# A change to a kernel

A Trainium2 kernel in raw Bass. Each change is traced through the code before it is run; then its result is given, and at the end why.

## The inputs

The reference program's inputs, by name, type and shape:

~~~text
L0_attn_x: float32 [4, 1024, 512]
L0_attn_wq: float32 [512, 512]
L0_attn_wk: float32 [512, 512]
L0_attn_wv: float32 [512, 512]
L0_attn_wo: float32 [512, 512]
L0_attn_bo: float32 [512]
L0_ffn_W1: float32 [2048, 512]
L0_ffn_b1: float32 [2048]
L0_ffn_W2: float32 [512, 2048]
L0_ffn_b2: float32 [512]
L1_attn_Wq: float32 [512, 512]
L1_attn_bq: float32 [512]
L1_attn_Wk: float32 [512, 512]
L1_attn_bk: float32 [512]
L1_attn_Wv: float32 [512, 512]
L1_attn_bv: float32 [512]
L1_attn_Wo: float32 [512, 512]
L1_attn_bo: float32 [512]
L1_ffn_W0: float32 [2048, 512]
L1_ffn_bias0: float32 [2048]
L1_ffn_W1: float32 [512, 2048]
L1_ffn_bias1: float32 [512]
~~~

## The kernel

This version passes the check below. Parts that the changes do not touch are left out, as marked.

~~~python
from contextlib import ExitStack
import numpy as np
import concourse.bass as bass
from concourse import mybir
F32 = mybir.dt.float32
F32R = mybir.dt.float32r
F16 = mybir.dt.float16
ALU = mybir.AluOpType
ACT = mybir.ActivationFunctionType
AX = mybir.AxisListType
P = 128
BATCH, SEQ, D, HID = 4, 1024, 512, 2048
# ... lines 13 to 16 left out
CH = 512
NCH = BATCH * SEQ // CH
# ... lines 19 to 45 left out
def split_loader(nc, ctx, name, stage, jobs):
# ... lines 47 to 50 left out
    def load(sp, first=0, last=len(jobs)):
# ... lines 52 to 59 left out
    def split_lo(dve, first=0, last=len(jobs)):
        for n, (_, hi, lo) in list(enumerate(jobs))[first:last]:
            dve.wait_ge(hi_done, n + 1)
            dve.tensor_tensor(lo, stage[:, n % slots, :], f32(hi), ALU.subtract).then_inc(lo_done, 1)
    return load, split_hi, split_lo, lo_done, len(jobs)
def batches(eng, body):
    with eng.Fori(0, BATCH - 1) as b:
        body(b, False)
    body(BATCH - 1, True)
# ... lines 69 to 84 left out
def phase_qkv0(nc, psum, ident, x, wq, wk, wv, q_dram, k_dram, v_dram, ffn_w, w_max):
    OUTS = 2 * GROUPS + CT
    with Phase(nc) as ctx:
# ... lines 88 to 98 left out
        piece_max = sb("p1_piece_max", [P, 2, BATCH], F32)
        jobs = [job for n, w in enumerate((wq, wk, wv)) for job in halves(w, w_hi[:, n, :, :], w_lo[:, n, :, :])]
        stage_v = stage[:, :, :]
        load_w, split_hi, split_lo, w_done, n_w = split_loader(nc, ctx, "p1_w", stage_v, jobs)
# ... lines 103 to 116 left out
        raw_v = [w.rearrange("(q k p) n -> q p k n", q=BATCH, p=P) for w in ffn_w]
        with nc.Block() as block:
# ... lines 119 to 135 left out
            def _(sp):
                load_w(sp)
                with sp.Fori(0, BATCH) as b:
# ... lines 139 to 149 left out
                for k in range(4):
                    sp.wait_ge(qk_stored[k], 1 + 16 * 4 * BATCH)
                for t in range(CT):
                    sp.wait_ge(v_stored[t], 1 + 16 * 2 * BATCH)
            @block.tensor
            def _(pe):
# ... lines 156 to 164 left out
                def body(b, last):
                    for c in range(2):
                        pe.wait_ge(xt_lo, 2 + 8 * b + 4 * c + 4)
                        for o in range(OUTS):
                            pe.wait_ge(w_done, n_w if o >= 2 * GROUPS else 2 * (o % 2) + 2)
                            if o < 2:
                                pe.wait_ge(qk_lo, 16 * b + 8 * c + 7 + o)
                            elif o < 6:
# ... lines 173 to 218 left out
            def _(dve):
# ... lines 220 to 227 left out
                split_lo(dve)
# ... lines 229 to 240 left out
                dve.wait_ge(piece_done, 2 + 2 * BATCH)
                dve.tensor_reduce(w_max[:, :], piece_max[:, :, :], AX.X, ALU.max).then_inc(piece_done, 1)
def phase_attention(nc, psum, ident, q_dram, k_dram, v_dram, o_dram, ffn_w, w_max, tern, kept):
    NU = BATCH * GROUPS
# ... lines 245 to 252 left out
    with Phase(nc) as ctx:
# ... lines 254 to 321 left out
        with nc.Block() as block:
# ... lines 323 to 412 left out
            def _(pe):
# ... lines 414 to 453 left out
                def second_pass(i, last):
                    before = None
                    for s in range(2):
                        u = 2 * i + s
                        entries = [] if last and s == 1 else list(range(S_PER_GROUP))
                        for step, (c, j) in enumerate(KEY_STEPS):
                            for quarter in range(4):
# ... lines 461 to 463 left out
                                elif before:
# ... lines 465 to 577 left out
class LayerNorm:
    FROM = 2 * CT
    def __init__(self, nc, ctx, name):
        sem = lambda k: ctx.semaphore(f"{name}_{k}")
        self.stats = ctx.enter_context(nc.sbuf_tensor(f"{name}_stats", [P, CT, 6], F32))
        self.meanvar = ctx.enter_context(nc.sbuf_tensor(f"{name}_meanvar", [P, CT, 2], F32))
        self.vareps = ctx.enter_context(nc.sbuf_tensor(f"{name}_vareps", [P, CT], F32))
        self.rstd = ctx.enter_context(nc.sbuf_tensor(f"{name}_rstd", [P, CT], F32))
        self.power = ctx.enter_context(nc.sbuf_tensor(f"{name}_power", [P, CT], F32))
        self.summed, self.got_stats, self.got_mean = sem("summed"), sem("got_stats"), sem("got_mean")
        self.passed = sem("passed")
        self.ready, self.eps_added, self.got_rstd, self.normed = sem("ready"), sem("eps_added"), sem("got_rstd"), sem("normed")
    def setup(self, pool):
        pool.memset(self.power[:, :], -0.5).then_inc(self.ready, 1)
        pool.wait_ge(self.ready, 1)
    def pool_part(self, pool, n):
        pool.wait_ge(self.got_mean, n * CT + CT)
        pool.sem_inc(self.passed, 1)
        pool.tensor_scalar(self.vareps[:, :], self.meanvar[:, :, 1], LN_EPS, None, ALU.add).then_inc(self.eps_added, 1)
        pool.wait_ge(self.eps_added, n + 1)
        pool.tensor_tensor(self.rstd[:, :], self.vareps[:, :], self.power[:, :], ALU.pow).then_inc(self.got_rstd, 1)
    def vector_part(self, dve, n, src, dst):
        self.find_statistics(dve, n, src)
        self.normalize_tiles(dve, n, src, dst)
    def find_statistics(self, dve, n, src):
        for t in range(CT):
            dve.wait_ge(self.summed, self.FROM + n * CT + t + 1)
            dve.bn_stats(self.stats[:, t, :], src(t)).then_inc(self.got_stats, 1)
        dve.wait_ge(self.got_stats, n * CT + CT)
        dve.sem_inc(self.passed, 1)
        for t in range(CT):
            dve.bn_aggr(self.meanvar[:, t, :], self.stats[:, t, :]).then_inc(self.got_mean, 1)
    def normalize_tiles(self, dve, n, src, dst):
        dve.wait_ge(self.got_rstd, n + 1)
        for t in range(CT):
            dve.tensor_scalar(dst(t), src(t), self.meanvar[:, t, 0:1], self.rstd[:, t:t + 1],
                              ALU.subtract, ALU.mult).then_inc(self.normed, 1)
def rows(vec):
    return vec.rearrange("(o n) -> o n", o=1).to_broadcast([P, vec.shape[0]])
def phase_out0(nc, psum, x, wo, bo, o_dram, x1_dram, tern, kept, alpha, next_x1):
    NT = tern.shape[2]
    PIECES = 4
    with Phase(nc) as ctx:
        sb = lambda n, s, d: ctx.enter_context(nc.sbuf_tensor(n, s, d))
        sem = ctx.semaphore
        stage = sb("p3_stage", [P, 2, KT * D // 2], F32)
        w_hi = sb("p3_w_hi", [P, KT, D], F32R)
        w_lo = sb("p3_w_lo", [P, KT, D], F32R)
        o_in = sb("p3_o", [P, 2, GROUPS, CH], F32)
        o_hi = sb("p3_o_hi", [P, 2, GROUPS, CH], F32R)
        o_lo = sb("p3_o_lo", [P, 2, GROUPS, CH], F32R)
        xs = sb("p3_x", [P, 2, CT, D], F32)
        x1 = sb("p3_x1", [P, 2, CT, D], F32)
        bias = sb("p3_bias", [P, D], F32)
        squares = sb("p3_squares", [P, NT // PIECES], F16)
        counts = sb("p3_counts", [P, 2, PIECES], F32)
        totals = sb("p3_totals", [P, 4], F32)
        totals_all = sb("p3_totals_all", [P, 4], F32)
        per_count = sb("p3_per_count", [P, 2], F32)
        load_w, split_hi, split_lo, w_done, n_w = split_loader(nc, ctx, "p3_w", stage[:, :, :], halves(wo, w_hi[:, :, :], w_lo[:, :, :]))
        ln = LayerNorm(nc, ctx, "p3_ln")
        banks = Banks(nc, ctx, "p3_bank", psum, 0, 8, 2 * CT)
        bias_loaded, next_loaded = sem("p3_bias_loaded"), sem("p3_next_loaded")
        o_loaded = [sem(f"p3_o_loaded{c}") for c in range(2)]
        x_loaded = [sem(f"p3_x_loaded{c}") for c in range(2)]
        o_hi_done, o_lo_done = sem("p3_o_hi_done"), sem("p3_o_lo_done")
        x_biased = sem("p3_x_biased")
        stored = [sem(f"p3_stored{c}", 1) for c in range(2)]
        counted, reduced, alpha_step = sem("p3_counted"), sem("p3_reduced"), sem("p3_alpha_step")
        x_v = x.rearrange("b (c t p) d -> b c p t d", c=2, p=P)
        def load_o(eng, b, c):
            src = o_dram[bass.ds(4 * b, GROUPS), :, c * CH:(c + 1) * CH].rearrange("g p t -> p g t")
            eng.dma_start(o_in[:, c, :, :], src).then_inc(o_loaded[c], 16)
        with nc.Block() as block:
            @block.sync
            def _(sp):
                load_w(sp)
                sp.wait_ge(o_loaded[0], 16)
                sp.dma_start(bias[:, :], rows(bo)).then_inc(bias_loaded, 16)
                for c in range(2):
                    sp.dma_start(xs[:, c, :, :], x_v[0, c]).then_inc(x_loaded[c], 16)
                def body(b, last):
                    for c in range(2):
# ... lines 661 to 671 stand in the diff
            @block.gpsimd
            def _(pool):
                ln.setup(pool)
                pool.wait_ge(bias_loaded, 16)
                def add_bias(b, c):
                    pool.wait_ge(x_loaded[c], 16 * b + 16)
                    pool.tensor_tensor(xs[:, c, :, :], xs[:, c, :, :], bias[:, None, :].to_broadcast([P, CT, D]), ALU.add).then_inc(x_biased, 1)
                for c in range(2):
                    add_bias(0, c)
                def body(b, last):
                    for c in range(2):
                        ln.pool_part(pool, 2 * b + c)
                        if not last:
                            add_bias(b + 1, c)
                batches(pool, body)
                pool.wait_ge(counted, 2 * PIECES + 2)
                pool.partition_all_reduce(totals_all[:, :], totals[:, :], P, bass.bass_isa.ReduceOp.add).then_inc(reduced, 1)
            @block.scalar
            def _(act):
                load_o(act, 0, 0)
                split_hi(act)
                load_o(act, 0, 1)
                def body(b, last):
                    for c in range(2):
                        act.wait_ge(o_loaded[c], 16 * b + 16)
                        banks.wait_filled(act, CT * c + CT - 1, b)
                        act.activation(o_hi[:, c, :, :], o_in[:, c, :, :], ACT.Copy).then_inc(o_hi_done, 1)
                        if not last:
                            act.wait_ge(o_lo_done, 2 * b + c + 1)
                            load_o(act, b + 1, c)
                batches(act, body)
            @block.tensor
            def _(pe):
                pe.wait_ge(w_done, n_w)
                def body(b, last):
                    for c in range(2):
                        pe.wait_ge(o_lo_done, 2 * b + c + 1)
                        for t in range(CT):
                            m = CT * c + t
                            tok = slice(t * P, (t + 1) * P)
                            pe.wait_ge(ln.summed, 8 * b + m + 1)
                            banks.fill(partials(pe, banks.bank(m), [
                                (o[:, c, k, tok], w[:, k, :]) for k in range(KT)
                                for o, w in ((o_hi, w_hi), (o_lo, w_hi), (o_hi, w_lo))]), m)
                batches(pe, body)
            @block.vector
            def _(dve):
                def count(n):
                    for q in range(PIECES):
                        part = f32(tern[:, n, q * NT // PIECES:(q + 1) * NT // PIECES])
                        if n + q > 0:
                            dve.wait_ge(counted, PIECES * n + q)
                        dve.tensor_tensor_reduce(squares[:, :], part, part, 1.0, 0.0, ALU.mult, ALU.add,
                                                 counts[:, n, q:q + 1]).then_inc(counted, 1)
                def o_split(b, c):
                    dve.wait_ge(o_hi_done, 2 * b + c + 1)
                    dve.tensor_tensor(o_lo[:, c, :, :], o_in[:, c, :, :], f32(o_hi[:, c, :, :]), ALU.subtract).then_inc(o_lo_done, 1)
                dve.sem_inc(ln.summed, ln.FROM)
                count(0)
                split_lo(dve)
                o_split(0, 0)
                count(1)
                o_split(0, 1)
                dve.wait_ge(counted, 2 * PIECES)
                dve.tensor_reduce(totals[:, 0:2], kept[:, :, :, :].rearrange("p n i k -> p n (i k)"), AX.X, ALU.add).then_inc(counted, 1)
                dve.tensor_reduce(totals[:, 2:4], counts[:, :, :], AX.X, ALU.add).then_inc(counted, 1)
                def body(b, last):
                    for c in range(2):
                        dve.wait_ge(x_biased, 2 * b + c + 1)
                        dve.wait_ge(stored[c], 1 + 16 * b)
                        for t in range(CT):
                            m = CT * c + t
                            banks.wait_full(dve, b, m)
                            dve.tensor_tensor(x1[:, c, t, :], banks.bank(m), xs[:, c, t, :], ALU.add).then_inc(ln.summed, 1)
                        tile = lambda t: x1[:, c, t, :]
                        ln.find_statistics(dve, 2 * b + c, tile)
                        if not last:
                            o_split(b + 1, c)
                        ln.normalize_tiles(dve, 2 * b + c, tile, tile)
                batches(dve, body)
# ... lines 752 to 757 left out
def phase_ffn0(nc, psum, ident, tern, alpha, b1, b2, x1, x1_dram, y_dram, y_max):
    with Phase(nc) as ctx:
# ... lines 760 to 782 left out
        with nc.Block() as block:
            @block.sync
            def _(sp):
                sp.dma_start(b1c[:, :], b1).then_inc(bias_loaded, 16)
                sp.dma_start(b2r[:, :], rows(b2)).then_inc(bias_loaded, 16)
                def load_x(b, c):
                    for k in range(2):
                        T.wait_filled(sp, k, 4 * b + 2 * c)
                    sp.dma_start(x1[:, :, :], x1_dram[2 * b + c].rearrange("(t p) d -> p t d", p=P)).then_inc(x_loaded, 16)
# ... lines 792 to 834 left out
            def _(pe):
# ... lines 836 to 852 left out
                def body(b, last):
# ... lines 854 to 867 left out
                    for c in range(2):
                        for t in range(HT):
                            if t < HT - 1:
                                hidden(b, c, t + 1)
                            elif not (c and last):
# ... lines 873 to 909 left out
def phase_linear_attention(nc, psum, ident, y_max, y_dram, x1_dram, wq, wk, wv, wo, bq, bk, bv, bo, decay_row, decay_col, residual, x3_dram, next_x3):
    TT = SEQ // P
    EXT = P + HPG
    with Phase(nc) as ctx:
        sb = lambda n, s, d: ctx.enter_context(nc.sbuf_tensor(n, s, d))
        sem = ctx.semaphore
        w_hi = sb("p5_w_hi", [P, 4, KT, D], F32R)
        w_lo = sb("p5_w_lo", [P, 4, KT, D], F32R)
# ... lines 918 to 922 left out
        qT = sb("p5_qT", [P, GROUPS, SEQ], F32)
# ... lines 924 to 935 left out
        load_w, split_hi, split_lo, w_done, n_w = split_loader(
            nc, ctx, "p5_w", qT[:, :, :], [job for n, w in enumerate((wq, wk, wv, wo)) for job in halves(w, w_hi[:, n, :, :], w_lo[:, n, :, :])])
        ln_a = LayerNorm(nc, ctx, "p5_ln_a")
        ln_b = LayerNorm(nc, ctx, "p5_ln_b")
        A = Banks(nc, ctx, "p5_abank", psum, 0, 4, 4 + 2 * TT + 4 * KT)
        B = Banks(nc, ctx, "p5_bbank", psum, 4, 4, 2 * (GROUPS + 2 * CT) + TT)
        a_x = lambda c, k: KT * c + k
        a_kv = lambda g: 2 * KT + g
        a_o = lambda t, half: 2 * KT + GROUPS + 2 * t + half
        a_oT = lambda c, k: 2 * KT + GROUPS + 2 * TT + KT * c + k
        b_q = lambda c, g: 3 * CT * c + g
        b_k = lambda c, t: 3 * CT * c + CT + t
        b_v = lambda c, t: 3 * CT * c + 2 * CT + t
        b_out = lambda t: 6 * CT + t
        built, consts_loaded = sem("p5_built"), sem("p5_consts_loaded")
        y_loaded = [sem(f"p5_y_loaded{c}") for c in range(2)]
        x1_loaded = sem("p5_x1_loaded")
        max_all, quant_ready = sem("p5_max_all"), sem("p5_quant_ready")
        rounding = sem("p5_rounding")
        t_hi, t_lo = sem("p5_t_hi"), sem("p5_t_lo", 1)
        q_relu, q_done = sem("p5_q_relu"), sem("p5_q_done")
        k_biased, k_done = sem("p5_k_biased"), sem("p5_k_done")
        v_done, kv_done = sem("p5_v_done"), sem("p5_kv_done")
        den_eps, den_inv, o_done = sem("p5_den_eps"), sem("p5_den_inv"), sem("p5_o_done")
        x2_biased, next_loaded = sem("p5_x2_biased"), sem("p5_next_loaded")
        passed = sem("p5_passed")
        residual_stored = [sem(f"p5_residual_stored{c}") for c in range(2)]
        residual_loaded = [sem(f"p5_residual_loaded{c}") for c in range(2)]
        x3_stored = [sem(f"p5_x3_stored{c}", 1) for c in range(2)]
        tok = lambda t: slice(t * P, (t + 1) * P)
        by_tile = lambda ap: ap.rearrange("p (t d) -> p t d", t=CT)
        tiles = lambda ap: ap.rearrange("(t p) d -> p t d", p=P)
        chunk = lambda ap, c: ap[:, CT * c:CT * c + CT, :]
        def load_y(eng, b, c):
            eng.dma_start(by_tile(ys[:, c, :]), tiles(y_dram[2 * b + c])).then_inc(y_loaded[c], 16)
        def load_x1(eng, b, c):
            eng.dma_start(by_tile(x1[:, :]), tiles(x1_dram[2 * b + c])).then_inc(x1_loaded, 16)
        with nc.Block() as block:
            @block.sync
            def _(sp):
                load_y(sp, 0, 0)
                load_x1(sp, 0, 0)
                load_y(sp, 0, 1)
                load_w(sp)
                sp.dma_start(bq_c[:, :], bq).then_inc(consts_loaded, 16)
                for n, vec in enumerate((bk, bv, bo)):
                    sp.dma_start(bias[:, n, :], rows(vec)).then_inc(consts_loaded, 16)
                sp.dma_start(dec_r[:, :], rows(decay_row)).then_inc(consts_loaded, 16)
                sp.dma_start(dec_c[:, :], decay_col).then_inc(consts_loaded, 16)
                sp.wait_ge(ln_a.summed, ln_a.FROM + CT)
                load_x1(sp, 0, 1)
                def body(b, last):
                    for c in range(2):
                        sp.wait_ge(x2_biased, 2 * b + c + 1)
                        sp.dma_start(tiles(residual[2 * b + c]), chunk(x2, c)).then_inc(residual_stored[c], 16)
                    for c in range(2):
                        sp.wait_ge(residual_stored[c], 16 * b + 16)
                        sp.sem_inc(passed, 1)
                        sp.wait_ge(t_lo, 1 + 16 * b + 8 + 4 * c + 4)
                        sp.sem_inc(passed, 1)
                        sp.dma_start(chunk(ks, c), tiles(residual[2 * b + c])).then_inc(residual_loaded[c], 16)
                    if last:
                        sp.wait_ge(x3_stored[0], 1 + 16 * b)
                        sp.dma_start(by_tile(next_x3[:, :]), tiles(x3_dram[0])).then_inc(next_loaded, 16)
                    for c in range(2):
                        sp.wait_ge(ln_b.normed, 8 * b + 4 * c + 4)
                        sp.dma_start(tiles(x3_dram[2 * b + c]), chunk(ks, c)).then_inc(x3_stored[c], 16)
                batches(sp, body)
                for c in range(2):
                    sp.wait_ge(x3_stored[c], 1 + 16 * BATCH)
                sp.wait_ge(next_loaded, 16)
            @block.gpsimd
            def _(pool):
                def build(n, ins):
                    ins.then_inc(built, 1)
                    pool.wait_ge(built, n)
                build(1, pool.memset(same_head[:, :], 0.0))
                for g in range(HPG):
                    build(2 + 2 * g, pool.memset(same_head[g * HD:(g + 1) * HD, g * HD:(g + 1) * HD], 1.0))
                    build(3 + 2 * g, pool.memset(same_head[g * HD:(g + 1) * HD, P + g:P + g + 1], 1.0))
                build(10, pool.memset(vs[:, :, :, P:P + 2], 1.0))
# ... lines 1017 to 1025 stand in the diff
                        pool.wait_ge(t_lo, 1 + 16 * b + 4 * c + 4)
                        part = chunk(x2, c)
                        pool.tensor_tensor(part, part, bias[:, 2:3, :].to_broadcast([P, CT, D]), ALU.add).then_inc(x2_biased, 1)
                    add_bias(0)
                    for c in range(2):
                        for g in range(GROUPS):
                            n = GROUPS * c + g
                            q = qT[:, g, c * CH:(c + 1) * CH]
                            pool.wait_ge(q_relu, 8 * b + n + 1)
                            pool.tensor_tensor(q, q, dec_r[:, c * CH:(c + 1) * CH], ALU.mult).then_inc(q_done, 1)
                        if c == 0:
                            add_bias(1)
                        for t in range(CT * c, CT * c + CT):
                            pool.wait_ge(k_biased, 8 * b + t + 1)
                            pool.sem_inc(ln_a.passed, 1)
                            pool.tensor_scalar(ks[:, t, :], ks[:, t, :], 0.0, dec_c[:, t:t + 1], ALU.max, ALU.mult).then_inc(k_done, 1)
                        if not last:
                            ln_a.pool_part(pool, 2 * b + 2 + c)
                    for c in range(2):
                        ln_b.pool_part(pool, 2 * b + c)
                batches(pool, body)
            @block.scalar
            def _(act):
                split_hi(act)
                act.wait_ge(consts_loaded, 16 * 6)
                def part_hi(b, c, entry):
                    for k in range(KT):
# ... lines 1053 to 1058 stand in the diff
                        for c in range(2):
                            load_y(act, b + 1, c)
                        load_x1(act, b + 1, 0)
                    for c in range(2):
                        if c == 1:
                            part_hi(b, 1, a_x)
                        if c == 1 and not last:
                            act.wait_ge(ln_a.summed, ln_a.FROM + 8 * b + 12)
                            load_x1(act, b + 1, 1)
                        for g in range(GROUPS):
                            m = b_q(c, g)
                            B.wait_full(act, b, m)
                            act.activation(qT[:, g, c * CH:(c + 1) * CH], B.bank(m), ACT.Relu, bias=bq_c[:, g:g + 1]).then_inc(q_relu, 1)
                    for c in range(2):
                        part_hi(b, c, a_oT)
                    if not last:
                        part_hi(b + 1, 0, a_x)
                batches(act, body)
            @block.tensor
            def _(pe):
                def transposes(b, c, entry, src):
                    for k in range(KT):
                        m = entry(c, k)
                        free_a(b, m)
                        for t in range(CT):
                            mm = pe.transpose(A.bank(m)[:, tok(t)], src(t)[:, tok(k)], ident[:, :])
                        A.fill(mm, m)
                def free_a(b, m):
                    prev = m - 4
                    if prev < 0:
                        pe.wait_ge(t_lo, 1 + 16 * b)
                    elif prev < a_kv(0):
                        pe.wait_ge(t_lo, 1 + 16 * b + prev + 1)
                    elif prev < a_o(0, 0):
                        pe.wait_ge(kv_done, 4 * b + prev - a_kv(0) + 1)
                    elif prev < a_oT(0, 0):
                        pe.wait_ge(o_done, 16 * b + prev - a_o(0, 0) + 1)
                    else:
                        pe.wait_ge(t_lo, 1 + 16 * b + 8 + prev - a_oT(0, 0) + 1)
                def x2_transposes(b, c):
# ... lines 1099 to 1105 stand in the diff
                        if prev < 0:
                            pe.wait_ge(ln_b.summed, 8 * b + 4 + m + 1)
                        elif prev < b_out(0):
                            c, kind, n = prev // (3 * CT), prev % (3 * CT) // CT, prev % CT
                            pe.wait_ge((q_relu, k_biased, v_done)[kind], 8 * b + CT * c + n + 1)
# ... lines 1111 to 1116 stand in the diff
                                pair = (a[:, c, k, a_cols], w[:, n, k, w_cols])
                                terms.append(pair if a_is_lhs else pair[::-1])
                        return terms
                    everything = slice(0, D)
                    for c in range(2):
                        pe.wait_ge(t_lo, 1 + 16 * b + 4 * c + 4)
                        for g in range(GROUPS):
                            free_b(b_q(c, g))
                            B.fill(partials(pe, B.bank(b_q(c, g)), product(c, 0, everything, tok(g), False)), b_q(c, g))
                        if c == 0:
                            x2_transposes(b, 1)
                        for n, entry in ((1, b_k), (2, b_v)):
                            for t in range(CT):
                                free_b(entry(c, t))
                                B.fill(partials(pe, B.bank(entry(c, t)), product(c, n, tok(t), everything, True)), entry(c, t))
                    pe.wait_ge(k_done, 8 * b + 8)
                    pe.wait_ge(v_done, 8 * b + 8)
                    for g in range(GROUPS):
                        m = a_kv(g)
                        free_a(b, m)
                        A.fill(partials(pe, A.bank(m)[:, 0:P + 2], [(ks[:, t, tok(g)], vs[:, t, g, :]) for t in range(TT)]), m)
                    pe.wait_ge(q_done, 8 * b + 8)
                    for t in range(TT):
                        for half in range(2):
                            m = a_o(t, half)
                            free_a(b, m)
                            if t == 0:
                                pe.wait_ge(kv_done, 4 * b + 2 * half + 2)
                            for g in (2 * half, 2 * half + 1):
                                mm = pe.matmul(A.bank(m)[:, (g % 2) * EXT:(g % 2 + 1) * EXT], qT[:, g, tok(t)], kv[:, g, :],
                                               start=True, stop=True)
                            A.fill(mm, m)
                    for c in range(2):
                        pe.wait_ge(o_done, 16 * b + 8 * c + 8)
                        transposes(b, c, a_oT, lambda t: o_tok[:, CT * c + t, :])
                    for c in range(2):
                        pe.wait_ge(t_lo, 1 + 16 * b + 8 + 4 * c + 4)
                        for t in range(CT):
                            m = b_out(CT * c + t)
                            free_b(m)
                            B.fill(partials(pe, B.bank(m), product(c, 3, tok(t), everything, True)), m)
                        if c == 0 and not last:
                            x2_transposes(b + 1, 0)
                batches(pe, body)
            @block.vector
            def _(dve):
                dve.sem_inc(ln_a.summed, ln_a.FROM)
                dve.sem_inc(ln_b.summed, ln_b.FROM)
                dve.wait_ge(max_all, 1)
                dve.tensor_scalar(quant[:, 1:2], quant[:, 0:1], 1.0 / QMAX, FP4_EPS, ALU.mult, ALU.add).then_inc(quant_ready, 1)
                dve.wait_ge(quant_ready, 1)
                dve.reciprocal(quant[:, 2:3], quant[:, 1:2]).then_inc(quant_ready, 1)
                dve.wait_ge(quant_ready, 2)
                def quantize(b, c):
                    y = ys[:, c, :]
                    dve.wait_ge(y_loaded[c], 16 * b + 16)
                    dve.tensor_scalar(y, y, quant[:, 2:3], ROUND, ALU.mult, ALU.add).then_inc(rounding, 1)
                    dve.wait_ge(rounding, 6 * b + 3 * c + 1)
                    dve.tensor_scalar(y, y, -ROUND, QMAX, ALU.add, ALU.min).then_inc(rounding, 1)
                    dve.wait_ge(rounding, 6 * b + 3 * c + 2)
                    dve.tensor_scalar(y, y, -QMAX, quant[:, 1:2], ALU.max, ALU.mult).then_inc(rounding, 1)
                def add_x1(b, c, first=False):
                    dve.wait_ge(rounding, 6 * b + 3 * c + 3)
                    dve.wait_ge(x1_loaded, 32 * b + 16 * c + 16)
                    if not first:
                        dve.wait_ge(residual_stored[c], 16 * b)
                    for t in range(CT):
                        cols = slice(t * D, (t + 1) * D)
                        dve.tensor_tensor(x2[:, CT * c + t, :], ys[:, c, cols], x1[:, cols], ALU.add).then_inc(ln_a.summed, 1)
                x2_tile = lambda c: (lambda t: x2[:, CT * c + t, :])
                def part_lo(b, c, entry, first):
                    for k in range(KT):
                        dve.wait_ge(t_hi, 16 * b + first + KT * c + k + 1)
                        dve.tensor_tensor(aT_lo[:, c, k, :], A.bank(entry(c, k)), f32(aT_hi[:, c, k, :]), ALU.subtract).then_inc(t_lo, 1)
                for c in range(2):
                    quantize(0, c)
                    add_x1(0, c, True)
                    ln_a.vector_part(dve, c, x2_tile(c), x2_tile(c))
                    if c == 0:
                        part_lo(0, 0, a_x, 0)
                dve.wait_ge(built, 10)
                dve.wait_ge(consts_loaded, 16 * 6)
                def body(b, last):
# ... lines 1200 to 1212 left out
                    for c in range(2):
# ... lines 1214 to 1217 left out
                        if not last:
                            ln_a.find_statistics(dve, 2 * b + 2 + c, x2_tile(c))
                        if c == 0 and not last:
                            ln_a.normalize_tiles(dve, 2 * b + 2, x2_tile(0), x2_tile(0))
# ... lines 1222 to 1247 left out
                    if not last:
                        ln_a.normalize_tiles(dve, 2 * b + 3, x2_tile(1), x2_tile(1))
# ... lines 1250 to 1261 left out
def phase_ffn1(nc, psum, w0, b0, w1, b1, x3_first, x3_dram, out):
    with Phase(nc) as ctx:
# ... lines 1264 to 1286 left out
        n_w = len(blocks)
        wide, n_slots = stage.shape[2], stage.shape[1]
        w_loaded = [sem(f"p6_w_loaded{k}") for k in range(n_slots)]
        w_hi_done, w_done = sem("p6_w_hi_done"), sem("p6_w_done")
# ... lines 1291 to 1304 left out
        stored = sem("p6_stored", 1)
        with nc.Block() as block:
            @block.sync
            def _(sp):
# ... lines 1309 to 1311 left out
                for i, (which, n) in enumerate(blocks):
                    src, hi, _ = block_views(which, n)
                    if i >= n_slots:
                        sp.wait_ge(w_done, i - n_slots + 1)
# ... lines 1316 to 1320 left out
                def body(b, last):
                    for c in range(2):
# ... lines 1323 to 1326 left out
                        sp.dma_start(tiles(out[2 * b + c]), res[:, :, :]).then_inc(stored, 16)
                batches(sp, body)
                sp.wait_ge(stored, 1 + 16 * NCH)
            @block.gpsimd
            def _(pool):
# ... lines 1332 to 1337 left out
                def body(b, last):
                    for c in range(2):
                        for t in range(HT):
# ... lines 1341 to 1349 left out
                            if t == HT // 4:
                                ln.pool_part(pool, 2 * b + c)
                batches(pool, body)
                ln.pool_part(pool, NCH)
# ... lines 1354 to 1374 left out
            def _(pe):
# ... lines 1376 to 1383 left out
                def hidden(b, c, t):
# ... lines 1385 to 1387 left out
                    pe.wait_ge(w_done, blocks.index(("w0", t // 2)) + 1)
# ... lines 1389 to 1395 left out
                def body(b, last):
                    def to_y(c, t):
                        pe.wait_ge(h_done, 2 + 2 * HT * b + HT * c + t + 1)
                        pe.wait_ge(w_done, blocks.index(("w1", t // 2)) + 1)
# ... lines 1400 to 1410 left out
                    for c in range(2):
                        for t in range(HT):
                            if t < HT - 1:
                                hidden(b, c, t + 1)
                            elif not (c and last):
# ... lines 1416 to 1421 left out
            def _(dve):
# ... lines 1423 to 1431 left out
                for i, (which, n) in enumerate(blocks):
# ... lines 1433 to 1437 left out
                    dve.tensor_tensor(lo, w, f32(hi), ALU.subtract).then_inc(w_done, 1)
                dve.wait_ge(bias_loaded, 16)
                def body(b, last):
                    for c in range(2):
# ... lines 1442 to 1447 left out
                        dve.wait_ge(stored, 1 + 32 * b + 16 * c)
# ... lines 1449 to 1453 left out
def build_program(nc, x, l0_wq, l0_wk, l0_wv, l0_wo, l0_bo, f0_w1, f0_b1, f0_w2, f0_b2,
                  l1_wq, l1_bq, l1_wk, l1_bk, l1_wv, l1_bv, l1_wo, l1_bo, f1_w0, f1_b0, f1_w1, f1_b1,
                  decay_row, decay_col, out):
    groups = BATCH * GROUPS
# ... lines 1458 to 1461 left out
    x1_dram = nc.dram_tensor("x1", [NCH, CH, D], F32)
# ... lines 1463 to 1465 left out
    with Phase(nc) as ctx:
# ... lines 1467 to 1469 left out
        with ExitStack() as layer0:
# ... lines 1471 to 1479 left out
            phase_out0(nc, psum, x, l0_wo, l0_bo, o_dram, x1_dram, tern, kept, alpha, ffn0_x1)
            phase_ffn0(nc, psum, ident, tern, alpha, f0_b1, f0_b2, ffn0_x1, x1_dram, y_dram, y_max)
        x3_first = ctx.enter_context(nc.sbuf_tensor("ffn1_x3", [P, CT * D], F32))
        phase_linear_attention(nc, psum, ident, y_max, y_dram, x1_dram, l1_wq, l1_wk, l1_wv, l1_wo,
                               l1_bq, l1_bk, l1_bv, l1_bo, decay_row, decay_col, residual, x3_dram, x3_first)
        phase_ffn1(nc, psum, f1_w0, f1_b0, f1_w1, f1_b1, x3_first, x3_dram, out.rearrange("b (c t) d -> (b c) t d", c=2))
def kernel(**inputs):
# ... lines 1487 to 1507 left out
    out = nc.dram_tensor("out", (BATCH, SEQ, D), F32, kind="ExternalOutput").ap()
# ... lines 1509 to 1511 left out
~~~

## The check

Each version is built for the chip and then run in the instruction-level simulator with its race detector on. The run must end, and the outputs must be finite and agree with the reference within bounds. A version can fail by a data race, a semaphore race, a deadlock, NaN or inf, wrong values, a read of memory that it has not written, or a refusal by the build. The simulator fills memory that was never written with NaN and refuses most reads of bytes that still belong to an earlier tile.

## Change 1, to the kernel above

~~~diff
--- before.py
+++ after.py
@@ -661,11 +661,12 @@
                         if not last:
                             sp.wait_ge(ln.summed, ln.FROM + 8 * b + 4 * c + 4)
                             sp.dma_start(xs[:, c, :, :], x_v[b + 1, c]).then_inc(x_loaded[c], 16)
+                        elif c == 0:
+                            sp.wait_ge(stored[0], 1 + 16 * b)
+                            sp.dma_start(next_x1[:, :, :], x1_dram[0].rearrange("(t p) d -> p t d", p=P)).then_inc(next_loaded, 16)
                         sp.wait_ge(ln.normed, 8 * b + 4 * c + 4)
                         sp.dma_start(x1_dram[2 * b + c].rearrange("(t p) d -> p t d", p=P), x1[:, c, :, :]).then_inc(stored[c], 16)
                 batches(sp, body)
-                sp.wait_ge(stored[0], 1 + 16 * BATCH)
-                sp.dma_start(next_x1[:, :, :], x1_dram[0].rearrange("(t p) d -> p t d", p=P)).then_inc(next_loaded, 16)
                 sp.wait_ge(next_loaded, 16)
                 for c in range(2):
                     sp.wait_ge(stored[c], 1 + 16 * BATCH)
@@ -1017,9 +1018,10 @@
                 ln_a.setup(pool)
                 ln_b.setup(pool)
                 pool.partition_all_reduce(quant[:, 0:1], y_max[:, :], P, bass.bass_isa.ReduceOp.max).then_inc(max_all, 1)
-                for c in range(2):
-                    split_lo(pool, n_w // 2 * c, n_w // 2 * (c + 1))
-                    ln_a.pool_part(pool, c)
+                split_lo(pool, 0, 2)
+                ln_a.pool_part(pool, 0)
+                split_lo(pool, 2)
+                ln_a.pool_part(pool, 1)
                 pool.wait_ge(consts_loaded, 16 * 6)
                 def body(b, last):
                     def add_bias(c):
@@ -1053,6 +1055,7 @@
                         A.wait_full(act, b, entry(c, k))
                         act.activation(aT_hi[:, c, k, :], A.bank(entry(c, k)), ACT.Copy).then_inc(t_hi, 1)
                 part_hi(0, 0, a_x)
+                act.wait_ge(w_done, n_w)
                 def body(b, last):
                     if not last:
                         act.wait_ge(ln_a.summed, ln_a.FROM + 8 * b + 8)
@@ -1099,7 +1102,6 @@
                     pe.wait_ge(ln_a.normed, 8 * b + 4 * c + 4)
                     transposes(b, c, a_x, lambda t: x2[:, CT * c + t, :])
                 x2_transposes(0, 0)
-                pe.wait_ge(w_done, n_w)
                 def body(b, last):
                     def free_b(m):
                         prev = m - 4
@@ -1111,6 +1113,7 @@
                         else:
                             pe.wait_ge(ln_b.summed, ln_b.FROM + 8 * b + prev - b_out(0) + 1)
                     def product(c, n, a_cols, w_cols, a_is_lhs):
+                        pe.wait_ge(w_done, 2 * n + 2)
                         terms = []
                         for k in range(KT):
                             for a, w in ((aT_hi, w_hi), (aT_lo, w_hi), (aT_hi, w_lo)):
~~~

### Trace

1. Hunks in order.
   - Out0 sync: the `next_x1` load from `x1_dram[0]` moves from after `batches` into the last batch at `c == 0`. Its wait drops from `1 + 16 * BATCH` to `1 + 16 * b` on `stored[0]`.
   - Linear attention, Pool: the lo split goes from two equal parts to jobs 0–1, then the rest. `ln_a.pool_part(pool, 0)` sits between them.
   - Linear attention, scalar: adds `act.wait_ge(w_done, n_w)` after `part_hi(0, 0, a_x)`.
   - Linear attention, tensor: removes `pe.wait_ge(w_done, n_w)` before the loop.
   - Linear attention, tensor: `product` gains `pe.wait_ge(w_done, 2 * n + 2)`.

2. Out0 load: is `x1_dram[0]` written when it is read? `stored[0]` starts at 1. Chunk 0 is stored for b = 0, 1, 2, 3 into `x1_dram[0]`, `[2]`, `[4]`, `[6]`, adding 16 each. In the last body b = 3, so the wait asks for 1 + 48 = 49. The sync queue has issued exactly three such stores by then, so 49 means all three have landed in full, the first included.

   Could 49 be made of partial counts from several DMAs in flight? The Trainium skill (DMA: Bandwidth & Descriptors) warns that two DMAs in flight on one semaphore can fill each other's count. Here the fourth store is not yet issued, so 49 is the full sum. Earlier stores are also one at a time: vector waits `stored[c]` at `1 + 16 * b` before rewriting `x1`, and the next store waits for `ln.normed`, which follows.

3. Can that wait block? Its increments come from stores already issued on the same queue, at b = 0..2. The next line waits for `ln.normed` as before. Nothing on other engines needs the load. After the loop, `sp.wait_ge(next_loaded, 16)` and both `stored[c]` waits at 65 remain, so the phase ends with everything landed.

   The removed wait of 65 on `stored[0]` is repeated in that closing loop. The load can overlap the stores to `x1_dram[5]`, `[6]` and `[7]`, which are other rows. `next_x1` is passed in from an outer allocation, and the printed lines of this phase touch it nowhere else. The phase's own SBUF tensors are live alongside it, as they were when the load came later. No race arises.

4. Pool split: which jobs exist? Four weights with two halves each give `n_w` = 8; the test `2 * (o % 2) + 2` in `phase_qkv0` fits two jobs per weight. `split_lo(pool, 0, 2)` covers 0, 1 and `split_lo(pool, 2)` covers 2..7, since `last=len(jobs)`. Each job is done once and in order. `w_done` is the returned `lo_done`, raised by Pool alone.

5. Does the earlier `pool_part(pool, 0)` make a cycle? It waits for `got_mean` 4. That needs `quantize(0, 0)` and `add_x1(0, 0, True)`: `max_all` (Pool, earlier), `y_loaded[0]` and `x1_loaded` 16. The last two are DMAs that sync issues before `load_w`. No weight is needed, so the wait ends.

   Jobs 0 and 1 need `hi_done` 1 and 2 from scalar. `qT` is [128, 4, 1024], so the stage view has four slots of 1024. The first four loads therefore have free slots; the reuse wait itself is in the left-out loader. If loads 4..7 wait for lo jobs 0..3, jobs 0 and 1 come early, and 2 and 3 come after `pool_part(pool, 0)`, which ends without any of those loads.

   Scalar then finishes `split_hi`. Vector's `part_lo(0, 0, a_x, 0)` waits for `t_hi`, after `split_hi`, and Pool keeps feeding slots meanwhile. `pool_part(pool, 1)` waits for `got_mean` 8, which lies after that `part_lo`; by then Pool has issued every split. The chain is acyclic. Sync's `load_x1(sp, 0, 1)` waits on `ln_a.summed` after `load_w`, and that count comes from vector's `add_x1(0, 0)`.

6. The removed tensor wait did two jobs: it kept matmuls from unfinished weights, and it kept writes of `qT` behind the last reads of the staging bytes, because `qT` is the stage. Take the second first. Without it, `product(0, 0, ...)` asks only for `w_done` 2, and later jobs can still use `qT`. The filled bank lets scalar write `qT[:, g, c * CH:(c + 1) * CH]` through Relu. Would that overwrite stage slots still to be read?

   The new `act.wait_ge(w_done, n_w)` stands before the loop that holds every Relu, so each Relu comes after all eight Pool reads. Scalar's own hi reads and the loading DMAs precede these through `hi_done` and Pool. Pool's later `qT` multiply waits for `q_relu`, so it is covered too.

7. Does scalar's added wait deadlock? Scalar has finished `split_hi` and `part_hi(0, 0, a_x)` before it. Pool reaches 8 by step 5 without anything scalar does later: `pool_part(pool, 0)` needs vector statistics only. The tensor queue may fill the four B banks and stop at `free_b` until scalar resumes. Vector's `part_lo` needs `t_hi` up to 4, which `part_hi` has already raised.

8. Weights: n = 0, 1, 2, 3 wait for 2, 4, 6, 8. Jobs are listed per weight in the order wq, wk, wv, wo, so weight n is jobs 2n and 2n+1. Is a count of 2 certain to mean jobs 0 and 1? The skill page on TensorE calls the Pool queue per-Q7 strict FIFO, and the GPSIMD reference completes an instruction only when all eight cores are done. A later split cannot complete before an earlier one.

   The hi half is covered because Pool waited for `hi_done` n + 1 before each lo. `product` is evaluated as an argument of `partials`, so its wait is emitted before those matmuls. Every printed use of `w_hi`/`w_lo` by tensor passes through `product`.

9. Loop trips: b = 0, c = 0 takes waits 2 for q, 4 for k, 6 for v. With c = 1 these already hold, and the output product asks for 8. In the middle and last batches all hold, as the semaphore only grows. The constants are Python integers, legal inside `Fori`; `phase_qkv0` likewise waits on `w_done` inside its body.

10. Earlier tensor work: does anything else change owner? First B fills wait for `ln_b.summed` at 4 + m + 1, at most 8, given by vector's starting `sem_inc`. Vector's uses of `bias` and `vs` wait on `consts_loaded` and `built` itself. While Pool still writes wv and wo slices, tensor reads other slices of the same tensors, so the bytes are disjoint. `x2_transposes(0, 1)` waits for `normed` 8, which needs `pool_part(pool, 1)` and closes as in step 5.

11. Weighing: no fault was found. The riskiest access is scalar's Relu into `qT` while it may still be staging; `act.wait_ge(w_done, n_w)` closes it. Next is the early `x1_dram[0]` read, closed by the count of 49. The remaining doubt is in the left-out loader lines. The forecast is that it passes.

Verdict before the run: it passes the check (chance of passing: 92 in 100).

### Result

The version passed the check.

## Why change 1 passed

A near version failed with a data race:

~~~text
RaceCondition: Single-core race (core 0)
WRITE(p5_qT) without proper synchronization with prior op READ(p5_qT) which is Pool instruction #857, but this WRITE is only synchronized with Pool instructions through #856.
Prior Instruction I-9234 :  PL TensorTensor wait:S[p5_w_hi]>=5 out=[dt.float32r@p5_w_lo_set+4096:[[8192, 128], [1, 1024]]] in=[dt.float32@p5_qT_set:[[4096, 128], [1, 1024]], dt.float32@p5_w_hi_set+4096:[[8192, 128], [1, 1024]]] op=AluOpType.subtract  update:S[p5_w_lo]++1
[cut]
~~~

From that version to this one:

~~~diff
--- before.py
+++ after.py
@@ -1056,4 +1056,5 @@
                         act.activation(aT_hi[:, c, k, :], A.bank(entry(c, k)), ACT.Copy).then_inc(t_hi, 1)
                 part_hi(0, 0, a_x)
+                act.wait_ge(w_done, n_w)
                 def body(b, last):
                     if not last:
~~~

It could most easily break at `qT`, which is also the staging buffer for the layer's weight loads: `split_loader(nc, ctx, "p5_w", qT[:, :, :], ...)`. Scalar's Relu writes `qT[:, g, c * CH:(c + 1) * CH]`, while Pool reads staged slots in `split_lo`.

With the tensor wait for `n_w` moved into `product` as `2 * n + 2`, the first q fills need `w_done` 2. A filled bank therefore does not show that Pool has finished reading the stage. Scalar's `act.wait_ge(w_done, n_w)`, before the loop with the Relus, does: it asks for all eight splits.

The near version lacks that line. Its message names Pool #857, which waits for `p5_w_hi` 5 and writes `p5_w_lo` at offset 4096 = 2 × 4 × 512. That is job 4, the first half of wv, read from slot 4 % 4 = 0 of `qT`. The unordered WRITE is not named; likely it is the Relu for g = 0, c = 0, whose 512 columns lie in slot 0. Its synchronization reaches Pool #856, likely job 3 through slot reuse in the left-out loader.

The deciding rule comes from the code and the message: a write to reused staging bytes must be ordered after the last read of them.

On a chip. No chip run of this version is shown, and a pass in the simulator leaves that open.

The trace in hindsight. The forecast was right. Step 6 decided it: it saw that the removed tensor wait also kept Relu writes off the staged bytes, and named the line that replaces it. The near version's race is that very hazard.

Recounted: waits 2, 4, 6, 8 for the four weights; 49 = 1 + 3 × 16 for the early load; 65 at the phase end; eight jobs over four slots.

Step 5's slot-reuse argument was conditional on left-out loader lines. The pass settles that the build and simulator met no deadlock there, and no race on the early `x1_dram[0]` read of steps 2 and 3.

To carry over. When a wait for all weights is split into a wait per weight, check whether the old wait also protected a staging buffer that later holds results, and that each engine writing it still waits for the last staged read.
